# A change to a kernel

A Trainium2 kernel in raw Bass. Each change is traced through the code before it is run; then its result is given, and at the end why.

## The inputs

The reference program's inputs, by name, type and shape:

~~~text
x: float32 [64, 64, 16, 16]
L0_conv_gamma1: float32 [64]
L0_conv_beta1: float32 [64]
L0_conv_w1: float32 [64, 64, 3, 3]
L0_conv_gamma2: float32 [64]
L0_conv_beta2: float32 [64]
L0_conv_w2: float32 [64, 64, 3, 3]
L0_conv_pat: int32 [3, 3]
L0_ffn_router_w: float32 [8, 64]
L0_ffn_w1: float32 [8, 682, 64]
L0_ffn_w2: float32 [8, 64, 682]
L0_ffn_w3: float32 [8, 682, 64]
~~~

## The kernel

This version passes the check below. Parts that the changes do not touch are left out, as marked.

~~~python
from contextlib import ExitStack
import concourse.bass as bass
from concourse import mybir
ALU = mybir.AluOpType
ACT = mybir.ActivationFunctionType
AX = mybir.AxisListType
F32 = mybir.dt.float32
F32R = mybir.dt.float32r
BF16 = mybir.dt.bfloat16
I32 = mybir.dt.int32
RED_MAX = bass.bass_isa.ReduceOp.max
ROUND = 1.5 * 2.0 ** 23
LEVELS = 15.0
NOT_CHOSEN = -1e30
def conv_moe_kernel(nc, x, gamma1, beta1, w1, gamma2, beta2, w2, pat, router_w, ew1, ew2, ew3, out):
    N, C, H, W = x.shape
    E, HID, _ = ew1.shape
    HW = H * W
    HALF = N // 2
    S = 512
    IMG = S // HW
    NS = HALF * HW // S
    G = S // 128
    GH = 2 * G
    NP = NS // 2
    GP = 2 * GH
    TOK = N * HW
    TAPS = 9
    ROW = C + 2
    T = 512
    TH = T // 2
    REG = TOK + T
    DUMMY = E * REG
    SNAPS = (4, 6, 8, 12, NS)
    FULL = [(2 * TOK * n // NS - E * (T - 1)) // T // 2 * 2 for n in SNAPS]
    AHEAD = SNAPS[1] + 1
    NF = FULL[-1]
    NH = ((2 * TOK - NF * T) // TH + E - 1 + 1) // 2 * 2
    NT = NF + NH // 2
    NPAD = E * (TH // 128)
    HT = HID // 128
    HR = HID - HT * 128
    KT = HT + 1
    WST = (2 * HT + 1) * 128
    LV = len(SNAPS)
    TAIL3 = 64
    assert NS == 16 and C == 64 and E == 8 and KT == 6 and HR <= 64 and NT % 2 == 0 and NPAD % 4 == 0
    xv = x.rearrange("(h p i) c a b -> h p c i (a b)", h=2, i=2 * IMG)
    outv = out.rearrange("(h p i) c a b -> h p c i (a b)", h=2, i=2 * IMG)
    xs = nc.dram_tensor("expert_rows", [E * REG + TH, ROW], F32).ap()
    yout = nc.dram_tensor("result_rows", [2 * TOK, C], F32).ap()
    wsc = nc.dram_tensor("expert_w13", [E * 128, WST], F32).ap()
    w2sc = nc.dram_tensor("expert_w2", [E * 128, KT * C], F32).ap()
    with ExitStack() as ctx:
        def sb(name, shape, dt=F32):
            return ctx.enter_context(nc.sbuf_tensor(name, shape, dt))
        def sem(name):
            return ctx.enter_context(nc.semaphore(name))
        bank = [ctx.enter_context(nc.psum_tensor(f"bank{i}", [128, 512], F32)) for i in range(8)]
        ident = sb("ident", [128, 128])
# ... lines 61 to 64 left out
        before = sb("before", [128, 128], BF16)
# ... lines 66 to 110 left out
        lg = sb("logits", [128, NS, GH, E])
        top2 = sb("second_minus_first", [128, NS, GH])
# ... lines 113 to 116 left out
        mm = sb("route_pref", [128, GP])
# ... lines 118 to 123 left out
        gate = sb("gates", [128, 2, NS, GH])
        gsum = sb("gate_sum", [128, NS, GH])
        tm = sb("tile_map_work", [128, 8, LV, E])
        run = sb("tile_map_sums", [128, 2, 2 * LV * E])
        th = sb("half_map_work", [128, 6, E])
        tcol = sb("tile_map_col", [128, 5])
        twide = sb("tile_map_wide", [128, 2, 128])
        expert_of = sb("tile_expert", [128, 2, 128])
        tmap = sb("tile_map", [1, 4, 128], I32)
# ... lines 133 to 146 left out
        def carve(*shape):
            n = 1
            for d in shape:
                n *= d
            v = cb[:, free[0]:free[0] + n]
            free[0] += n
            assert free[0] <= NS * S
            if len(shape) == 1:
                return v
            names = "abc"[:len(shape)]
            return v.rearrange(f"p ({' '.join(names)}) -> p {' '.join(names)}",
                               **{names[i]: shape[i] for i in range(1, len(shape))})
# ... lines 159 to 168 left out
        RING = 4
# ... lines 170 to 225 left out
        ex_rdy = sem("exp_ready")
        ex_go = sem("exp_go")
        dummy_out = sem("dummy_out")
        map_rdy = sem("map_cols_ready")
        mapT_rdy = sem("map_turned")
        tmap_rdy = sem("tile_map_ready")
# ... lines 232 to 234 left out
        xr_in = [[sem(f"{n}_rows_in{u}") for u in range(2)] for n in ("tile", "second")]
        wt_in = [[sem(f"{n}_w_in{u}") for u in range(2)] for n in ("tile", "second")]
        split_rdy = sem("split_ready")
        xt_rdy = sem("xT_ready")
        xt_sb = sem("xT_copied")
        h1_rdy = sem("h1_ready")
        h3_rdy = sem("h3_ready")
        silu_rdy = sem("silu_ready")
        mul_rdy = sem("hidden_ready")
        w2_rdy = sem("w2_done")
        y_sb = sem("y_copied")
        ro_rdy = sem("rows_out_ready")
        yr_sb = sem("y_rows_ready")
        y_out = [sem(f"y_scatter{u}") for u in range(2)]
        yk_in = [sem(f"results_in{v}") for v in range(RING)]
        g0_rdy = sem("gated_first_ready")
        g2_rdy = sem("gated_second_ready")
        g1_rdy = sem("gated_sum_ready")
        fin_rdy = sem("sum_turned")
        o_rdy = sem("out_ready")
        o_out = sem("out_stored")
        passed = sem("passed")
        def wait_apart(eng, sem_, value):
            eng.wait_ge(sem_, value)
            eng.sem_inc(passed, 1)
        def stripe(t, s):
            return t[:, bass.ds(s * S, S)]
        def pipelined(eng, front, back, n):
            front(0, 0)
            front(1, 1)
            back(0, 0)
# ... lines 266 to 276 left out
        def pairs(eng, step):
            step(0, first=True)
            with eng.Fori(1, NP - 2) as p:
                step(p)
            step(NP - 2, last=2)
            step(NP - 1, last=1)
        def tiles(eng, tile):
            tile(0, 0, (0, 0, 0), first=True)
            tile(1, 1, (0, 0, 0))
            tile(2, 0, (0, 0, 0))
            tile(3, 1, (0, 0, 0))
            with eng.Fori(2, NF // 2 - 1) as pair_:
                j = 2 * pair_
                tile(j, 0, (0, 0, 0))
                tile(j + 1, 1, (0, 0, 0))
            tile(NF - 2, 0, (0, 0, 1))
            tile(NF - 1, 1, (0, 1, 1))
            with eng.Fori(NF // 2, NT // 2 - 1) as pair_:
                j = 2 * pair_
                tile(j, 0, (1, 1, 1))
                tile(j + 1, 1, (1, 1, 1))
            tile(NT - 2, 0, (1, 1, 1), last=2)
            tile(NT - 1, 1, (1, 1, 1), last=1)
# ... lines 300 to 303 left out
        def w_bank(b):
            return bank[6 + b % 2]
# ... lines 306 to 308 left out
        def gate_of(k, p):
            return gate[:, k, bass.ds(2 * p, 2), :].rearrange("p a g -> p (a g)").unsqueeze(2).broadcast_to([128, GP, C])
        NSMALL = 2 + 1 + 1
        block = ctx.enter_context(nc.Block())
        @block.sync
        def _(sp):
# ... lines 315 to 333 left out
            def weights_in(e):
                for k, w in enumerate((ew1, ew3)):
                    we = w.rearrange("e h c -> e (h c)")
                    sp.dma_start(wr[:, k, :, :].rearrange("p t c -> p (t c)"),
                                 we[bass.ds(e, 1), 0:HT * 128 * C].rearrange("a (p n) -> (a p) n", p=128)
                                 ).then_inc(w_in, 16)
                    sp.dma_start(wt[TAIL3 * k:TAIL3 * k + HR, :],
                                 we[bass.ds(e, 1), HT * 128 * C:HID * C].rearrange("a (p n) -> (a p) n", p=HR)
                                 ).then_inc(w_in, 16)
            def weights2_in(e):
                sp.dma_start(wr2[:], ew2[bass.ds(e, 1), :, :].rearrange("a c h -> (a c) h")).then_inc(w2_in, 16)
            def weights_out(e):
                sp.dma_start(wsc[bass.ds(e * 128, 128), :], wstk[:].bitcast(F32)).then_inc(w_out, 16)
                sp.dma_start(w2sc[bass.ds(e * 128, 128), :], w2s[:].rearrange("p k c -> p (k c)")).then_inc(w_out, 16)
# ... lines 348 to 357 left out
            sp.wait_ge(dummy_out, 16)
            sp.wait_ge(tmap_rdy, 1)
            sp.wait_ge(w_out, 32 * E)
            def scattered(stripes):
                for u in range(2):
                    sp.wait_ge(scat[u], 16 * 2 * GH * (stripes // 2))
            def load_rows(j, u, two=0):
                sp.wait_ge(split_rdy, j + 1)
                n = T >> two
                for i in range(1 + two):
                    at = tmap[0:1, two, bass.ds(2 * j - 2 * NF + i if two else j, 1)]
                    src = sp.value_load(at, min_val=0, max_val=DUMMY if two else DUMMY - T)
                    sp.dma_start(xrow[u][:, 2 * i:2 * i + n // 128, :],
                                 xs[bass.ds(src, n), :].rearrange("(p g) c -> p g c", g=n // 128)
                                 ).then_inc(xr_in[i][u], 16)
            def load_weights(j, u, two=0, first=False):
                for i in range(1 + two):
                    at = tmap[0:1, 2 + two, bass.ds(2 * j - 2 * NF + i if two else j, 1)]
                    exp = sp.value_load(at, min_val=0, max_val=(E - 1) * 128)
                    if not first and i == 0:
                        sp.wait_ge(h1_rdy, KT * j - KT)
                    sp.dma_start(wbuf[i][u].bitcast(F32), wsc[bass.ds(exp, 128), :]).then_inc(wt_in[i][u], 16)
                    if not first and i == 0:
                        sp.wait_ge(w2_rdy, KT // 2 * j - KT // 2 + 2)
                    sp.dma_start(w2buf[i][u].rearrange("p k c -> p (k c)"), w2sc[bass.ds(exp, 128), :]
                                 ).then_inc(wt_in[i][u], 16)
            scattered(SNAPS[0])
            for u in range(2):
                load_rows(u, u)
                load_weights(u, u, first=True)
            for u in range(2):
                load_rows(2 + u, u)
            for level in range(LV):
                if level:
                    scattered(SNAPS[level])
                with sp.Fori(FULL[level - 1] // 2 - 1 if level else 1, FULL[level] // 2 - 1) as pair_:
                    j = 2 * pair_
                    for u in range(2):
                        load_weights(j + u, u)
                        load_rows(j + u + 2, u)
            for u in range(2):
                sp.wait_ge(pad_out[u], 16 * NPAD // 2)
            for u in range(2):
                load_weights(NF - 2 + u, u)
                load_rows(NF + u, u, two=1)
            with sp.Fori(NF // 2, NT // 2 - 1) as pair_:
                j = 2 * pair_
                for u in range(2):
                    load_weights(j + u, u, two=1)
                    load_rows(j + u + 2, u, two=1)
            for u in range(2):
                load_weights(NT - 2 + u, u, two=1)
            for u in range(2):
                sp.wait_ge(y_out[u], 64 * (NT // 2))
            def results(p, v):
                sp.wait_ge(fin_rdy, 2 * p + 2)
                for k in range(2):
                    sp.dma_start(yk[k][v].rearrange("q (i n) -> q i n", i=2),
                                 yout[bass.ds(p * 4 * S + k * TOK, 4 * S), :]
                                 .rearrange("(i q g) c -> q i (g c)", i=2, g=GH)).then_inc(yk_in[v], 16)
# ... lines 418 to 422 left out
        def _(pool):
            def made(ins, n=[0]):
                n[0] += 1
                ins.then_inc(p_step, 1)
                pool.wait_ge(p_step, n[0])
            made(nc.gpsimd.memset(ident[:], 0.0))
            made(nc.gpsimd.affine_select(out=ident[:], in_=ident[:], compare_op=ALU.not_equal, fill=1.0,
# ... lines 430 to 446 left out
            ins.then_inc(zero_p, 1)
            pool.wait_ge(wm_rdy, 1)
            made(nc.gpsimd.partition_all_reduce(wmax_all[:], wmax[:], C, RED_MAX))
            P = nc.gpsimd
            made(P.tensor_copy(patf[:], pati[:]))
            made(P.tensor_scalar(wrec[:], wmax_all[:], 2.0, None, ALU.mult))
            pool.sem_inc(wma_rdy, 1)
            pool.wait_ge(wrec_rdy, 1)
            for k in range(2):
                made(P.tensor_scalar(wc[:, k, :], wc[:, k, :], wrec[:, k:k + 1], 0.5, ALU.mult, ALU.add))
# ... lines 457 to 464 left out
            with pool.Fori(0, NS) as s:
                pool.wait_ge(y_rdy, s + 2)
                nc.gpsimd.tensor_tensor(stripe(xb, s), stripe(xb, s), stripe(yb, s), ALU.add).then_inc(x_res, 1)
            def stage(s, u):
                wait_apart(pool, slot_rdy, s + 1)
                if not isinstance(s, int) or s >= 2:
                    wait_apart(pool, scat[u], (s - u) * 128)
                nc.gpsimd.tensor_copy(rows[u][:], rows_all[:, bass.ds(s, 1)].rearrange("p a g r -> p (a g r)"))
                nc.gpsimd.tensor_copy(slot[u][:], slot_all[:, bass.ds(s, 1)].rearrange("p a k -> p (a k)")
                                      ).then_inc(staged, 1)
                wait_apart(pool, staged, s + 1)
            def scatter(u, k):
                for g in range(GH):
                    nc.gpsimd.indirect_dma_start(
                        xs, bass.IndirectOffsetOnAxis(ap=slot[u][:, k * GH + g:k * GH + g + 1], axis=0),
                        rows[u][:, g * ROW:g * ROW + ROW], None).then_inc(scat[u], 16)
            def scatter_stripe(s, u):
                stage(s, u)
                scatter(u, 0)
                scatter(u, 1)
# ... lines 485 to 491 left out
            def scatter_y(j, u):
                wait_apart(pool, yr_sb, j + 3)
                for g in range(4):
                    nc.gpsimd.indirect_dma_start(
                        yout, bass.IndirectOffsetOnAxis(ap=destc[u][:, g:g + 1], axis=0),
                        yrow[u][:, g, :], None, bounds_check=2 * TOK - 1, oob_is_err=False
                    ).then_inc(y_out[u], 16)
            def scatter_pad(n, u):
                if not isinstance(n, int) or n >= 2:
                    pool.wait_ge(pad_out[u], (n - u) * 8)
                nc.gpsimd.tensor_copy(pads[u][:], padi_flat[:, bass.ds(n, 1)]).then_inc(pad_cp, 1)
                wait_apart(pool, pad_cp, n + 1)
                nc.gpsimd.indirect_dma_start(
                    xs, bass.IndirectOffsetOnAxis(ap=pads[u][:], axis=0),
                    pad_rows[:, 0, :], None).then_inc(pad_out[u], 16)
            def four_tiles(j, s, u):
                stage(s, u)
                scatter(u, 0)
                scatter_y(j, 0)
                scatter_y(j + 1, 1)
                scatter(u, 1)
                scatter_y(j + 2, 0)
                scatter_y(j + 3, 1)
# ... lines 515 to 519 left out
            padi_flat = padi[:].rearrange("p i e -> p (i e)")
            pool.wait_ge(padi_rdy, 1)
            J0, J1 = 4 * late, 4 * late + NPAD // 2
            assert J1 < NF - 2
            def pads_and_tiles(n, j):
                for v in range(2):
                    scatter_pad(n + 2 * v, 0)
                    scatter_pad(n + 2 * v + 1, 1)
                    scatter_y(j + v, v)
            pads_and_tiles(0, J0)
            with pool.Fori(1, NPAD // 4) as turn:
                pads_and_tiles(4 * turn, J0 + 2 * turn)
            with pool.Fori(J1 // 2, NT // 2) as pair_:
                j = 2 * pair_
                for u in range(2):
                    scatter_y(j + u, u)
            def gate2(p, v):
                pool.wait_ge(yk_in[v], (p - v) * (32 // RING) + 32)
                y = yk[1][v].rearrange("p (g c) -> p g c", g=GP)
                nc.gpsimd.tensor_tensor(y, y, gate_of(1, p), ALU.mult).then_inc(g2_rdy, 1)
            with pool.Fori(0, NP // RING) as turn:
                for v in range(RING):
                    gate2(RING * turn + v, v)
        @block.scalar
        def _(act):
            act.sem_inc(c1_rdy, 2)
            act.sem_inc(x1_kept, 2)
            act.sem_inc(y_sb, 1)
            act.wait_ge(small_in, 16 * NSMALL)
            nc.scalar.activation(wc[:], wc[:], ACT.Tanh).then_inc(th_rdy, 1)
            def square(p, v):
                for u in range(2):
                    s = 2 * p + u
                    act.wait_ge(cen_rdy, s + 1)
                    if u == 0:
                        act.wait_ge(var_rdy, p + 1)
                    nc.scalar.activation(sq[:, u, :], cen_ps[v][u][:], ACT.Square).then_inc(sq_rdy, 1)
                    nc.scalar.activation(stripe(yb, s), cen_ps[v][u][:], ACT.Copy).then_inc(y_cen, 1)
            def sd(p, v):
                act.wait_ge(sd_rdy, 2 * p + 1)
                nc.scalar.activation(st[:, 1, :], st[:, 0, :], ACT.Sqrt).then_inc(sd_rdy, 1)
            pipelined(act, square, sd, NP)
            def affine(l, s, u):
                act.wait_ge(qp_rdy, s + l * NS + 1)
                nc.scalar.activation(qt[u][:], stripe(cb if l else yb, s), ACT.Relu,
                                     bias=aff[:, l, 1:2], scale=aff[:, l, 0:1]).then_inc(q_rdy, 1)
            def keep_conv1(s, u):
                act.wait_ge(cv_rdy, s + 3)
                nc.scalar.activation(stripe(cb, s), conv_ps[u][:], ACT.Copy).then_inc(c1_rdy, 1)
# ... lines 569 to 575 left out
            def squares(p):
                for u in range(2):
                    s = 2 * p + u
                    act.wait_ge(x1_rdy, s + 3)
                    nc.scalar.activation(stripe(xb, s), x1[u][:], ACT.Copy).then_inc(x1_kept, 1)
                for u in range(2):
                    act.wait_ge(rT_rdy, 2 * p + u + 1)
                    nc.scalar.activation(sq[:, u, :], rT_ps[u][:], ACT.Square).then_inc(rs_rdy, 1)
            def route(p, first=False, last=0):
                act.wait_ge(rsd_rdy, 2 * p + 1)
                nc.scalar.activation(st[:, 1, :], st[:, 0, :], ACT.Sqrt).then_inc(rsd_rdy, 1)
# ... lines 587 to 607 left out
            act.wait_ge(ex_go, 1)
            nc.scalar.activation(lg[:], lg[:], ACT.Exp).then_inc(ex_rdy, 1)
            nc.scalar.activation(top2[:], top2[:], ACT.Exp).then_inc(ex_rdy, 1)
            def silu(j, k):
                m = 128 if k < HT else HR
                act.wait_ge(h1_rdy, KT * j + k + 1)
                nc.scalar.activation(sbuf[k % 3][0:m, :], h1_ps[k % 3][0:m, :], ACT.Silu).then_inc(silu_rdy, 1)
            def copy_xT(j, u, part):
                if part == 0:
                    act.wait_ge(xt_rdy, j + 1)
                    nc.scalar.activation(xT[0][u][:], turn_ps[:], ACT.Copy)
                    nc.scalar.activation(xT[1][u][0:C, :], turn_ps[C:2 * C, :], ACT.Copy)
                else:
                    nc.scalar.activation(xT[1][u][C:2 * C, :], turn_ps[0:C, :], ACT.Copy).then_inc(xt_sb, 1)
            def copy_y(j, u):
                act.wait_ge(w2_rdy, KT // 2 * j + KT // 2 + 2)
                act.wait_ge(ro_rdy, j + 1)
                nc.scalar.activation(ysb[u], y_ps[:], ACT.Copy).then_inc(y_sb, 1)
            def tile(j, u, two, first=False, last=0):
                if not first:
                    copy_y(j - 1, 1 - u)
# ... lines 629 to 644 left out
            def store(p):
                act.wait_ge(o_rdy, 2 * p + 6)
                for h in range(2):
                    act.dma_start(outv[h, bass.ds(p, 1)].rearrange("a c i p -> (a c) i p"),
                                  xb[64 * h:64 * h + 64, bass.ds(2 * S * p, 2 * S)]
                                  .rearrange("c (i p) -> c i p", i=2 * IMG)).then_inc(o_out, 16)
# ... lines 651 to 653 left out
        def _(dve):
            class Chain:
                base = 0
                def begin(self, n=0, per=0):
                    self.at, self.k, self.per = n, 0, per
                    return self
                def __call__(self, ins, *between):
                    self.k += 1
                    ins.then_inc(self.sem, 1)
                    for work in between:
                        work()
                    dve.wait_ge(self.sem, self.base + self.at * self.per + self.k)
                def end(self):
                    assert self.k == self.per, self.k
            def chain(name):
                c = Chain()
                c.sem = sem(name)
                return c
            V = nc.vector
# ... lines 673 to 698 left out
            dve.wait_ge(th_rdy, 1)
            V.tensor_reduce(wmax[:], wc[:], AX.X, ALU.max, apply_absolute_value=True).then_inc(wm_rdy, 1)
            one(V.tensor_reduce(rwm[:], rw[:], AX.X, ALU.add))
            one(V.tensor_scalar(rwm[:], rwm[:], -1.0 / C, None, ALU.mult))
            V.tensor_scalar(rwc[:, 0, :], rw[:], rwm[:, 0:1], None, ALU.add)
            V.tensor_scalar(rwc[:, 1, :], rw[:], rwm[:, 0:1], None, ALU.add).then_inc(rr_rdy, 1)
            def rstd(c, *between):
                var, sd_, r, w = (st[:, k] for k in range(4))
                fill = [(f,) for f in between] + [()] * (4 - len(between))
                c(V.reciprocal(r, sd_), *fill[0])
                c(V.tensor_tensor(w, var, r, ALU.mult), *fill[1])
                c(V.tensor_tensor(w, w, r, ALU.mult), *fill[2])
                c(V.tensor_scalar(w, w, -0.5, 1.5, ALU.mult, ALU.add), *fill[3])
                c(V.tensor_tensor(r, r, w, ALU.mult))
            ln = chain("vector_layernorm")
            def spread(p, v):
                c = ln.begin(p, 5)
                dve.wait_ge(var_rdy, p + 2)
                V.tensor_scalar(st[:, 0, :], var_ps[v][:, 0:GP], 1e-6, None, ALU.add).then_inc(sd_rdy, 1)
                dve.wait_ge(sd_rdy, 2 * p + 2)
                rstd(c)
                dve.wait_ge(bc_rdy, 2 * p + 2)
                V.tensor_copy(wide[:], st[:, 2, :].unsqueeze(2).broadcast_to([128, GP, C])).then_inc(rstd_rdy, 1)
                c.end()
            def norm(p, v):
                for u in range(2):
                    s = 2 * p + u
                    dve.wait_ge(bc_rdy, s + 3)
                    dve.wait_ge(y_cen, s + 1)
                    V.tensor_tensor(stripe(yb, s), stripe(yb, s), bc_ps[u][:], ALU.mult).then_inc(y_rdy, 1)
                for u in range(2):
                    s = 2 * p + u
                    dve.wait_ge(y_rdy, s + 2)
                    V.bn_stats(bn[:, 0, bass.ds(s, 1), :].rearrange("p a n -> p (a n)"), stripe(yb, s))
            dve.wait_ge(wma_rdy, 1)
            V.reciprocal(wrec[:], wrec[:]).then_inc(wrec_rdy, 1)
            pipelined(dve, spread, norm, NP)
            dve.wait_ge(zero_p, 1)
# ... lines 737 to 742 left out
            V.tensor_copy(rwt[0:64, 0:E], bank[7][0:64, 0:E])
            V.tensor_copy(rwt[64:128, E:2 * E], bank[7][64:128, 0:E]).then_inc(rwt_rdy, 1)
            def batch_norm(l, of):
                one(V.bn_aggr(mv[:, l, :], bn[:, l].rearrange("p s n -> p (s n)")))
# ... lines 747 to 765 left out
                V.scalar_tensor_tensor(aff[:, l, 1:2], gb[:, 2 * l + 1:2 * l + 2], LEVELS, t[:, 3:4],
                                       ALU.mult, ALU.subtract).then_inc(aff_rdy, 1)
            q_chain = chain("vector_quant")
            def quant_round(l, s, u):
                dve.wait_ge(q_rdy, s + l * NS + 1)
                V.tensor_scalar(qt[u][:], qt[u][:], LEVELS, ROUND, ALU.min, ALU.add).then_inc(q_chain.sem, 1)
            def quant_pad(l, s, u):
                dve.wait_ge(q_chain.sem, s + l * NS + 1)
                dve.wait_ge(cv_rdy, s + l * NS + 1)
                V.tensor_scalar(qpad[u][:, :, 1:H + 1, 1:W + 1],
                                qt[u][:].rearrange("p (i a b) -> p i a b", i=IMG, a=H), -ROUND, None,
                                ALU.add).then_inc(qp_rdy, 1)
            def quantise(l, s, u):
                quant_round(l, s, u)
                quant_pad(l, s, u)
            b_chain = chain("vector_conv1_stats")
            def stats1(s, u):
                dve.wait_ge(c1_rdy, s + 3)
                c = b_chain.begin(s, 1)
                c(V.bn_stats(bn[:, 1, bass.ds(s, 1), :].rearrange("p a n -> p (a n)"), stripe(cb, s)))
                c.end()
# ... lines 787 to 793 left out
            def add_conv(p, u):
                s = 2 * p + u
                dve.wait_ge(cv_rdy, s + NS + 3)
                dve.wait_ge(x_res, NS)
                dve.wait_ge(x1_kept, s + 1)
                dve.wait_ge(lg_rdy, p + 1)
                V.scalar_tensor_tensor(x1[u][:], conv_ps[u][:], 1.0 / (LEVELS * LEVELS), stripe(xb, s),
                                       ALU.mult, ALU.add).then_inc(x1_rdy, 1)
            def of_pair(t, p):
                v = t[:, bass.ds(2 * p, 2)]
                return v.rearrange("p a g e -> p (a g) e") if len(t.shape) == 4 else v.rearrange("p a g -> p (a g)")
            def route(p, first=False, last=0):
                c = r_chain.begin(p, 21)
                wideof = lambda a, n: a.unsqueeze(2).broadcast_to([128, a.shape[1], n])
# ... lines 808 to 810 left out
                def high():
                    dve.wait_ge(w_in, 64 * p + 64)
                    V.tensor_copy(wsp[:, 0:2 * HT, 0, :], wr_)
                    V.tensor_copy(wsp[:, 2 * HT, 0, :], wt[:]).then_inc(ws_rdy, 1)
                def low(n):
                    def work():
                        dve.wait_ge(ws_rdy, 2 * p + 1)
                        a = slice(4 * n, min(4 * n + 4, 2 * HT))
                        ins = V.tensor_tensor(wsp[:, a, 1, :], wr_[:, a], wsp[:, a, 0, :].bitcast(F32), ALU.subtract)
                        if 4 * n + 4 >= 2 * HT:
                            V.tensor_tensor(wsp[:, 2 * HT, 1, :], wt[:], wsp[:, 2 * HT, 0, :].bitcast(F32), ALU.subtract
                                            ).then_inc(ws_rdy, 1)
                    return work
                def norm_rows(u):
                    def work():
                        rows_s = rows_all[:, bass.ds(2 * p + u, 1)].rearrange("p a g r -> p (a g) r")
                        ins = V.tensor_tensor(rows_s[:, :, 0:C], rT_ps[u][:].rearrange("p (g c) -> p g c", c=C),
                                              wideof(st[:, 2, GH * u:GH * u + GH], C), ALU.mult)
                        if u == 1:
                            ins.then_inc(rn_rdy, 1)
                    return work
# ... lines 832 to 877 left out
            pairs(dve, route)
            V.memset(mm[:], 0.0).then_inc(ex_go, 1)
            for level, n in enumerate(SNAPS):
                one(V.tensor_copy(counts[:, level, :], bases[:, n // 2 - 1, :]))
# ... lines 882 to 887 left out
            V.tensor_copy(padi[:], padf[:]).then_inc(padi_rdy, 1)
            one(V.tensor_scalar(tmp, cnt, -(T / 2 - 0.5), 1.0 / T, ALU.add, ALU.mult))
            one(V.tensor_scalar(cum, tmp, ROUND, -ROUND, ALU.add, ALU.add))
            V.memset(begin[:, 0, :], 0.0)
            one(V.tensor_copy(begin[:, 1:LV, :], cum[:, 0:LV - 1, :]))
            one(V.tensor_tensor(tiles_of, cum, begin, ALU.subtract))
            Z = LV * E
            def less_before(out_, of):
                n = of.shape[1]
                one(V.tensor_copy(run[:, 0, Z:Z + n], of))
                step, at = 1, 0
                while step < n:
                    one(V.tensor_tensor(run[:, 1 - at, Z:Z + n], run[:, at, Z:Z + n],
                                        run[:, at, Z - step:Z - step + n], ALU.add))
                    step, at = 2 * step, 1 - at
                one(V.tensor_tensor(out_, of, run[:, at, Z:Z + n], ALU.subtract))
            less_before(flat(tmp), flat(tiles_of))
            rest, first, nh, ah, inh, less = (th[:, k] for k in range(6))
            one(V.tensor_scalar(first, tmp[:, LV - 1, :], float(NF), 0.0, ALU.add, ALU.max))
            one(V.tensor_tensor(first, first, tiles_of[:, LV - 1, :], ALU.min))
            one(V.tensor_tensor(first, first, begin[:, LV - 1, :], ALU.add))
            one(V.tensor_scalar(first, first, float(T), None, ALU.mult))
            one(V.tensor_tensor(rest, cnt[:, LV - 1, :], first, ALU.subtract))
            one(V.tensor_scalar(nh, rest, TH / 2 - 0.5, 1.0 / TH, ALU.add, ALU.mult))
            one(V.tensor_scalar(nh, nh, ROUND, -ROUND, ALU.add, ALU.add))
            less_before(less, nh)
            def place(a_, in_t, less_, n_of, start, rows_, reg, exps, col):
                one(V.tensor_scalar(a_, less_, tile_no[:, 0:1], None, ALU.add))
                one(V.tensor_tensor(in_t, a_, n_of, ALU.is_lt))
                one(V.scalar_tensor_tensor(in_t, a_, 0.0, in_t, ALU.is_ge, ALU.mult))
                one(V.scalar_tensor_tensor(a_, a_, float(rows_), start, ALU.mult, ALU.add))
                one(V.tensor_tensor(a_, a_, reg, ALU.add))
                one(V.tensor_tensor(a_, a_, in_t, ALU.mult))
                one(V.tensor_reduce(tcol[:, col:col + 1], a_, AX.X, ALU.add))
                if col:
                    one(V.tensor_reduce(tcol[:, 4:5], in_t, AX.X, ALU.add))
                one(V.tensor_tensor(in_t, in_t, exps, ALU.mult))
                one(V.tensor_reduce(tcol[:, 2 + col:3 + col], in_t, AX.X, ALU.add))
            one(V.tensor_scalar(begin, begin, float(T), None, ALU.mult))
            place(flat(a), flat(in_), flat(tmp), flat(tiles_of), flat(begin), T, flat(region[:]),
                  flat(expert_no[:]), 0)
            place(ah, inh, less, nh, first, TH, region[:, 0, :], expert_no[:, 0, :], 1)
            one(V.tensor_scalar(tcol[:, 4:5], tcol[:, 4:5], -float(DUMMY), float(DUMMY), ALU.mult, ALU.add))
            V.tensor_tensor(tcol[:, 1:2], tcol[:, 1:2], tcol[:, 4:5], ALU.add)
            V.tensor_copy(twide[:], tcol[:, 2:4].unsqueeze(2).broadcast_to([128, 2, 128])).then_inc(map_rdy, 1)
            dve.wait_ge(mapT_rdy, 1)
            V.tensor_scalar(expert_of[:].rearrange("p a n -> p (a n)"), bank[5][:, 256:512], -1.0, float(E),
                            ALU.mult, ALU.add)
            V.tensor_copy(tmap[:, 0:2, :].rearrange("p a n -> p (a n)"), bank[5][0:1, 0:256])
            V.tensor_scalar(tmap[:, 2:4, :].rearrange("p a n -> p (a n)"), bank[5][0:1, 256:512], 128.0, None,
                            ALU.mult).then_inc(tmap_rdy, 1)
            g0, g1 = gate[:, 0], gate[:, 1]
            dve.wait_ge(ex_rdy, 2)
            one(V.tensor_reduce(gsum[:], lg[:], AX.X, ALU.add))
            one(V.reciprocal(g0, gsum[:]))
            one(V.tensor_tensor(g1, top2[:], g0, ALU.mult))
            one(V.scalar_tensor_tensor(gsum[:], g0, 1e-9, g1, ALU.add, ALU.add))
            one(V.reciprocal(gsum[:], gsum[:]))
            for k in range(2):
                one(V.tensor_tensor(gate[:, k], gate[:, k], gsum[:], ALU.mult))
            d_chain = chain("vector_split")
            def split(j, u, two=0):
                c = d_chain.begin(j, 2)
                dve.wait_ge(xr_in[0][u], (j - u) * 8 + 16)
                if two:
                    dve.wait_ge(xr_in[1][u], (j - NF - u) * 8 + 16)
                if not isinstance(j, int) or j >= 2:
                    dve.wait_ge(xt_rdy, j - 1)
                xr = xrow[u][:, :, 0:C]
                n = 4 >> two
                for i in range(1 + two):
                    at = bass.ds(2 * j - 2 * NF + i if two else j, 1)
                    ins = V.tensor_scalar(second[u][:, n * i:n * i + n], xrow[u][:, n * i:n * i + n, C + 1],
                                          expert_of[:, two, at], float(TOK), ALU.not_equal, ALU.mult)
                c(ins)
                V.tensor_tensor(dest_all[:, bass.ds(j, 1), :].rearrange("p a g -> p (a g)"), second[u][:],
                                xrow[u][:, :, C], ALU.add)
                c(V.tensor_copy(hl[u][:, :, 0, :].bitcast(F32R), xr))
                V.tensor_tensor(hl[u][:, :, 1, :], xr, hl[u][:, :, 0, :], ALU.subtract).then_inc(split_rdy, 1)
                c.end()
            def hidden(j, u, k):
                n = KT * j + k
                m = 128 if k < HT else HR
                dve.wait_ge(silu_rdy, n + 1)
                if k < HT:
                    dve.wait_ge(h3_rdy, HT * j + k + 1)
                    h3 = h3_ps[k % 3][:]
                else:
                    h3 = h1_ps[k % 3][TAIL3:TAIL3 + HR, :]
                dve.wait_ge(w2_rdy, KT // 2 * j + k // 2 + 1)
                V.tensor_tensor(hbuf[(2 * u + k) % 4][0:m, :], sbuf[k % 3][0:m, :], h3, ALU.mult).then_inc(mul_rdy, 1)
            def rows_out(j, u):
                dve.wait_ge(ro_rdy, j + 3)
                if not isinstance(j, int) or j >= 2:
                    dve.wait_ge(y_out[u], (j - u) * 32)
                V.tensor_copy(destc[u][:], dest_all[:, bass.ds(j, 1), :].rearrange("p a g -> p (a g)"))
                V.tensor_reduce(yrow[u], turn_ps[:].rearrange("p (g h c) -> p g c h", g=4, h=2), AX.X, ALU.add
                                ).then_inc(yr_sb, 1)
            def tile(j, u, two, first=False, last=0):
                for k in range(2, KT):
                    hidden(j, u, k)
                    if k == 4:
                        if not last:
                            split(j + 2, u, two[2])
                        if not first:
                            rows_out(j - 1, 1 - u)
                if last != 1:
                    hidden(j + 1, 1 - u, 0)
                    hidden(j + 1, 1 - u, 1)
            split(0, 0)
            split(1, 1)
            hidden(0, 0, 0)
            hidden(0, 0, 1)
            tiles(dve, tile)
            rows_out(NT - 1, 1)
            def gate1(p, v):
                dve.wait_ge(yk_in[v], (p - v) * (32 // RING) + 32)
                y = yk[0][v].rearrange("p (g c) -> p g c", g=GP)
                V.tensor_tensor(y, y, gate_of(0, p), ALU.mult).then_inc(g0_rdy, 1)
            def add(p, v):
                for u in range(2):
                    s = 2 * p + u
                    dve.wait_ge(fin_rdy, s + 9)
                    V.tensor_tensor(stripe(xb, s), stripe(xb, s), fin_ps[v % 2][u][:], ALU.add).then_inc(o_rdy, 1)
            def both(p, v):
                dve.wait_ge(g2_rdy, p + 1)
                dve.wait_ge(g0_rdy, p + 1)
                V.tensor_tensor(yk[0][v], yk[0][v], yk[1][v], ALU.add).then_inc(g1_rdy, 1)
            with dve.Fori(0, NP // RING) as turn:
                for v in range(RING):
                    gate1(RING * turn + v, v)
# ... lines 1019 to 1023 left out
        def _(pe):
# ... lines 1025 to 1032 left out
            def centred(p, v):
                for u in range(2):
                    s = 2 * p + u
                    pe.wait_ge(x_in[v], (p - v) * 16 + 32)
                    if not isinstance(p, int) or p >= 2:
                        pe.wait_ge(y_cen, s - 3)
                    mm(cen_ps[v][u][:], centre[:], stripe(xb, s), start=True, stop=True).then_inc(cen_rdy, 1)
            def var(p, v):
                pe.wait_ge(sq_rdy, 2 * p + 2)
                for g in range(2 * G):
                    ins = mm(var_ps[v][:, 2 * g:2 * g + 2],
                             sq[:].rearrange("p u n -> p (u n)")[:, 128 * g:128 * g + 128], half_col[:],
                             start=True, stop=True)
                ins.then_inc(var_rdy, 1)
            def spread(p):
                pe.wait_ge(rstd_rdy, p + 1)
                for u in range(2):
                    if not isinstance(p, int) or p >= 1:
                        pe.wait_ge(y_rdy, 2 * p + u)
                    for g in range(G):
                        ins = mm(bc_ps[u][:, 128 * g:128 * g + 128],
                                 wide[:].rearrange("p g c -> p (g c)")[:, S * u + 128 * g:S * u + 128 * g + 128],
                                 ident[:], start=True, stop=True)
                    ins.then_inc(bc_rdy, 1)
            def step(p, v):
                if not isinstance(p, int) or p < NP - 2:
                    centred(p + 2, v)
                if not isinstance(p, int) or p < NP - 1:
                    var(p + 1, 1 - v)
                spread(p)
# ... lines 1063 to 1080 left out
            pe.wait_ge(rr_rdy, 1)
            nc.tensor.transpose(bank[7][:, 0:E], rwc[:].rearrange("e d c -> e (d c)"), ident[0:E, 0:E]).then_inc(rT2, 1)
            pe.wait_ge(wb_rdy, 2)
            def pair_up(l):
                pe.wait_ge(agg_rdy, l + 1)
                mm(bank[6][:, 0:2], pair[:], mv2[:, l, :], start=True, stop=True).then_inc(pr_rdy, 1)
            def conv(l, s, u):
                pe.wait_ge(qp_rdy, s + l * NS + 3)
                if l == 0:
                    pe.wait_ge(c1_rdy, s + 1)
                else:
                    pe.wait_ge(x1_rdy, s + 1)
                for t in range(TAPS):
                    ky, kx = divmod(t, 3)
                    ins = mm(conv_ps[u][:], wblk[:, l, t, :], qpad[u][:, :, ky:ky + H, kx:kx + W],
                             start=t == 0, stop=t == TAPS - 1)
                ins.then_inc(cv_rdy, 1)
# ... lines 1098 to 1101 left out
            def turn_rows(p):
                pe.wait_ge(rn_rdy, p + 1)
                for u in range(2):
                    pe.wait_ge(x1_rdy, 2 * p + u + 3)
                    for g in range(G):
                        ins = mm(rT_ps[u][:, 128 * g:128 * g + 128], x1[u][:, 128 * g:128 * g + 128],
                                 centre[:], start=True, stop=True)
                    ins.then_inc(rT_rdy, 1)
                for u in range(2):
                    for g in range(G):
                        ins = mm(lg_ps[:, 16 * (G * u + g):16 * (G * u + g) + 16], x1[u][:, 128 * g:128 * g + 128],
                                 rwt[:], start=True, stop=True)
                ins.then_inc(lg_rdy, 1)
            def conv_pair(p):
                for u in range(2):
                    conv(1, 2 * p + u, u)
            def stack_weights(p):
# ... lines 1119 to 1131 left out
                nc.tensor.transpose(w_bank(3)[0:HR, C * HT:C * KT], wr2[:, HT * 128:HID],
                                    ident[0:C, 0:C]).then_inc(wt_ps, 1)
            def route(p, first=False, last=0):
                stack_weights(p)
                if last != 1:
                    turn_rows(p + 1)
                pe.wait_ge(ch_rdy, p + 2)
                mm(pos_ps, before[:], chosen[:].rearrange("p g e -> p (g e)"), start=True, stop=False)
                for g in range(GP):
                    n = GP - g
                    ins = mm(pos_ps[:, E * (g + 1):E * (GP + 1)].rearrange("p (g e) -> p g e", e=E), ones_bf[:],
                             chosen[:, g, :].unsqueeze(1).broadcast_to([128, n, E]), start=False, stop=g == GP - 1)
                ins.then_inc(pos_rdy, 1)
                if not last:
                    conv_pair(p + 2)
            conv_pair(0)
            turn_rows(0)
            conv_pair(1)
            pairs(pe, route)
            pe.wait_ge(map_rdy, 1)
            for i in range(2):
                mm(bank[5][0:1, 128 * i:128 * i + 128], tcol[:, i:i + 1], ident[:], start=True, stop=True)
                ins = mm(bank[5][:, 256 + 128 * i:384 + 128 * i], twide[:, i, :], ident[:], start=True, stop=True)
            ins.then_inc(mapT_rdy, 1)
            def turn(j, u, first=False):
                pe.wait_ge(split_rdy, j + 3)
                if not first:
                    pe.wait_ge(yr_sb, j)
                for g in range(4):
                    ins = nc.tensor.transpose(turn_ps[:, 128 * g:128 * g + 128],
                                              hl[u][:, g, :, :].rearrange("p d c -> p (d c)"), ident[:])
                ins.then_inc(xt_rdy, 1)
            def up(j, u, k, two=0):
                n = KT * j + k
                if k == 0:
                    pe.wait_ge(wt_in[0][u], (j - u) * 16 + 32)
                    if two:
                        pe.wait_ge(wt_in[1][u], (j - NF - u) * 16 + 32)
                    pe.wait_ge(xt_sb, j + 1)
                pe.wait_ge(mul_rdy, n + 1)
# ... lines 1172 to 1182 left out
            def down(j, u, k, two=0):
                if k == 0:
                    pe.wait_ge(y_sb, j + 1)
                wait_apart(pe, mul_rdy, KT * j + k + 5)
                for e in range(1 + two):
                    rows_ = slice(TH * e, TH * e + (T >> two))
                    for i in range(k, k + 2):
                        m = 128 if i < HT else HR
                        h = 64 * (i % 2)
                        ins = mm(y_ps[h:h + 64, rows_], w2buf[e][u][0:m, i, :], hbuf[(2 * u + i) % 4][0:m, rows_],
                                 start=i < 2 and e == 0, stop=i >= KT - 2 and e == two)
                ins.then_inc(w2_rdy, 1)
            def rows_out(j, u, last=False):
                pe.wait_ge(y_sb, j + 2)
                if not last:
                    pe.wait_ge(xt_sb, j + 3)
                else:
                    pe.wait_ge(yr_sb, j + 2)
                for g in range(4):
                    ins = nc.tensor.transpose(turn_ps[:, 128 * g:128 * g + 128], ysb[u][:, 128 * g:128 * g + 128],
                                              ident[:])
                ins.then_inc(ro_rdy, 1)
            def tile(j, u, two, first=False, last=0):
                if last != 1:
                    turn(j + 1, 1 - u, first)
# ... lines 1208 to 1224 left out
            def turn_back(p, v):
                pe.wait_ge(g1_rdy, p + 1)
                pe.wait_ge(o_rdy, 2 * p + 2)
                for u in range(2):
                    for g in range(G):
                        ins = nc.tensor.transpose(fin_ps[v % 2][u][:, 128 * g:128 * g + 128],
                                                  yk[0][v][:, S * u + 128 * g:S * u + 128 * g + 128], ident[:])
                    ins.then_inc(fin_rdy, 1)
# ... lines 1233 to 1235 left out
_INS = ['x', 'L0_conv_gamma1', 'L0_conv_beta1', 'L0_conv_w1', 'L0_conv_gamma2', 'L0_conv_beta2', 'L0_conv_w2',
        'L0_conv_pat', 'L0_ffn_router_w', 'L0_ffn_w1', 'L0_ffn_w2', 'L0_ffn_w3']
def kernel(**inputs):
# ... lines 1239 to 1244 left out
    for name in _INS:
        a = np.ascontiguousarray(inputs[name])
        arrays[f"in_{name}"] = a
        args.append(nc.dram_tensor(f"in_{name}", a.shape, mb.dt.from_np(a.dtype), kind="ExternalInput").ap())
    shape = inputs['x'].shape
    args.append(nc.dram_tensor("out_0", shape, mb.dt.from_np(np.dtype("float32")), kind="ExternalOutput").ap())
# ... lines 1251 to 1254 left out
~~~

## The check

Each version is built for the chip and then run in the instruction-level simulator with its race detector on. The run must end, and the outputs must be finite and agree with the reference within bounds. A version can fail by a data race, a semaphore race, a deadlock, NaN or inf, wrong values, a read of memory that it has not written, or a refusal by the build. The simulator fills memory that was never written with NaN and refuses most reads of bytes that still belong to an earlier tile.

## Change 1, to the kernel above

~~~diff
--- before.py
+++ after.py
@@ -31,9 +31,9 @@
     TH = T // 2
     REG = TOK + T
     DUMMY = E * REG
-    SNAPS = (4, 6, 8, 12, NS)
+    SNAPS = (4, 6, 8, 10, 12, 14, NS)
     FULL = [(2 * TOK * n // NS - E * (T - 1)) // T // 2 * 2 for n in SNAPS]
-    AHEAD = SNAPS[1] + 1
+    AHEAD = SNAPS[0] + 1
     NF = FULL[-1]
     NH = ((2 * TOK - NF * T) // TH + E - 1 + 1) // 2 * 2
     NT = NF + NH // 2
@@ -247,6 +247,7 @@
         yr_sb = sem("y_rows_ready")
         y_out = [sem(f"y_scatter{u}") for u in range(2)]
         yk_in = [sem(f"results_in{v}") for v in range(RING)]
+        gate_rdy = sem("gates_ready")
         g0_rdy = sem("gated_first_ready")
         g2_rdy = sem("gated_second_ready")
         g1_rdy = sem("gated_sum_ready")
@@ -395,6 +396,7 @@
                     for u in range(2):
                         load_weights(j + u, u)
                         load_rows(j + u + 2, u)
+            sp.wait_ge(tmap_rdy, 2)
             for u in range(2):
                 sp.wait_ge(pad_out[u], 16 * NPAD // 2)
             for u in range(2):
@@ -537,6 +539,7 @@
                 pool.wait_ge(yk_in[v], (p - v) * (32 // RING) + 32)
                 y = yk[1][v].rearrange("p (g c) -> p g c", g=GP)
                 nc.gpsimd.tensor_tensor(y, y, gate_of(1, p), ALU.mult).then_inc(g2_rdy, 1)
+            pool.wait_ge(gate_rdy, 1)
             with pool.Fori(0, NP // RING) as turn:
                 for v in range(RING):
                     gate2(RING * turn + v, v)
@@ -902,15 +905,6 @@
                     step, at = 2 * step, 1 - at
                 one(V.tensor_tensor(out_, of, run[:, at, Z:Z + n], ALU.subtract))
             less_before(flat(tmp), flat(tiles_of))
-            rest, first, nh, ah, inh, less = (th[:, k] for k in range(6))
-            one(V.tensor_scalar(first, tmp[:, LV - 1, :], float(NF), 0.0, ALU.add, ALU.max))
-            one(V.tensor_tensor(first, first, tiles_of[:, LV - 1, :], ALU.min))
-            one(V.tensor_tensor(first, first, begin[:, LV - 1, :], ALU.add))
-            one(V.tensor_scalar(first, first, float(T), None, ALU.mult))
-            one(V.tensor_tensor(rest, cnt[:, LV - 1, :], first, ALU.subtract))
-            one(V.tensor_scalar(nh, rest, TH / 2 - 0.5, 1.0 / TH, ALU.add, ALU.mult))
-            one(V.tensor_scalar(nh, nh, ROUND, -ROUND, ALU.add, ALU.add))
-            less_before(less, nh)
             def place(a_, in_t, less_, n_of, start, rows_, reg, exps, col):
                 one(V.tensor_scalar(a_, less_, tile_no[:, 0:1], None, ALU.add))
                 one(V.tensor_tensor(in_t, a_, n_of, ALU.is_lt))
@@ -926,25 +920,27 @@
             one(V.tensor_scalar(begin, begin, float(T), None, ALU.mult))
             place(flat(a), flat(in_), flat(tmp), flat(tiles_of), flat(begin), T, flat(region[:]),
                   flat(expert_no[:]), 0)
+            V.tensor_copy(twide[:, 0, :], tcol[:, 2:3].broadcast_to([128, 128])).then_inc(map_rdy, 1)
+            dve.wait_ge(mapT_rdy, 1)
+            V.tensor_scalar(expert_of[:, 0, :], bank[5][:, 128:256], -1.0, float(E), ALU.mult, ALU.add)
+            V.tensor_copy(tmap[:, 0, :], bank[5][0:1, 0:128])
+            V.tensor_scalar(tmap[:, 2, :], bank[5][0:1, 128:256], 128.0, None, ALU.mult).then_inc(tmap_rdy, 1)
+            rest, first, nh, ah, inh, less = (th[:, k] for k in range(6))
+            one(V.tensor_scalar(first, tmp[:, LV - 1, :], float(NF), 0.0, ALU.add, ALU.max))
+            one(V.tensor_tensor(first, first, tiles_of[:, LV - 1, :], ALU.min))
+            one(V.scalar_tensor_tensor(first, first, float(T), begin[:, LV - 1, :], ALU.mult, ALU.add))
+            one(V.tensor_tensor(rest, cnt[:, LV - 1, :], first, ALU.subtract))
+            one(V.tensor_scalar(nh, rest, TH / 2 - 0.5, 1.0 / TH, ALU.add, ALU.mult))
+            one(V.tensor_scalar(nh, nh, ROUND, -ROUND, ALU.add, ALU.add))
+            less_before(less, nh)
             place(ah, inh, less, nh, first, TH, region[:, 0, :], expert_no[:, 0, :], 1)
             one(V.tensor_scalar(tcol[:, 4:5], tcol[:, 4:5], -float(DUMMY), float(DUMMY), ALU.mult, ALU.add))
             V.tensor_tensor(tcol[:, 1:2], tcol[:, 1:2], tcol[:, 4:5], ALU.add)
-            V.tensor_copy(twide[:], tcol[:, 2:4].unsqueeze(2).broadcast_to([128, 2, 128])).then_inc(map_rdy, 1)
-            dve.wait_ge(mapT_rdy, 1)
-            V.tensor_scalar(expert_of[:].rearrange("p a n -> p (a n)"), bank[5][:, 256:512], -1.0, float(E),
-                            ALU.mult, ALU.add)
-            V.tensor_copy(tmap[:, 0:2, :].rearrange("p a n -> p (a n)"), bank[5][0:1, 0:256])
-            V.tensor_scalar(tmap[:, 2:4, :].rearrange("p a n -> p (a n)"), bank[5][0:1, 256:512], 128.0, None,
-                            ALU.mult).then_inc(tmap_rdy, 1)
-            g0, g1 = gate[:, 0], gate[:, 1]
-            dve.wait_ge(ex_rdy, 2)
-            one(V.tensor_reduce(gsum[:], lg[:], AX.X, ALU.add))
-            one(V.reciprocal(g0, gsum[:]))
-            one(V.tensor_tensor(g1, top2[:], g0, ALU.mult))
-            one(V.scalar_tensor_tensor(gsum[:], g0, 1e-9, g1, ALU.add, ALU.add))
-            one(V.reciprocal(gsum[:], gsum[:]))
-            for k in range(2):
-                one(V.tensor_tensor(gate[:, k], gate[:, k], gsum[:], ALU.mult))
+            V.tensor_copy(twide[:, 1, :], tcol[:, 3:4].broadcast_to([128, 128])).then_inc(map_rdy, 1)
+            dve.wait_ge(mapT_rdy, 2)
+            V.tensor_scalar(expert_of[:, 1, :], bank[5][:, 384:512], -1.0, float(E), ALU.mult, ALU.add)
+            V.tensor_copy(tmap[:, 1, :], bank[5][0:1, 256:384])
+            V.tensor_scalar(tmap[:, 3, :], bank[5][0:1, 384:512], 128.0, None, ALU.mult).then_inc(tmap_rdy, 1)
             d_chain = chain("vector_split")
             def split(j, u, two=0):
                 c = d_chain.begin(j, 2)
@@ -1000,6 +996,17 @@
             hidden(0, 0, 1)
             tiles(dve, tile)
             rows_out(NT - 1, 1)
+            g0, g1 = gate[:, 0], gate[:, 1]
+            dve.wait_ge(ex_rdy, 2)
+            one(V.tensor_reduce(gsum[:], lg[:], AX.X, ALU.add))
+            one(V.reciprocal(g0, gsum[:]))
+            one(V.tensor_tensor(g1, top2[:], g0, ALU.mult))
+            one(V.scalar_tensor_tensor(gsum[:], g0, 1e-9, g1, ALU.add, ALU.add))
+            one(V.reciprocal(gsum[:], gsum[:]))
+            for k in range(2):
+                ins = V.tensor_tensor(gate[:, k], gate[:, k], gsum[:], ALU.mult)
+            ins.then_inc(gate_rdy, 1)
+            dve.wait_ge(gate_rdy, 1)
             def gate1(p, v):
                 dve.wait_ge(yk_in[v], (p - v) * (32 // RING) + 32)
                 y = yk[0][v].rearrange("p (g c) -> p g c", g=GP)
@@ -1148,11 +1155,11 @@
             turn_rows(0)
             conv_pair(1)
             pairs(pe, route)
-            pe.wait_ge(map_rdy, 1)
             for i in range(2):
-                mm(bank[5][0:1, 128 * i:128 * i + 128], tcol[:, i:i + 1], ident[:], start=True, stop=True)
-                ins = mm(bank[5][:, 256 + 128 * i:384 + 128 * i], twide[:, i, :], ident[:], start=True, stop=True)
-            ins.then_inc(mapT_rdy, 1)
+                pe.wait_ge(map_rdy, i + 1)
+                mm(bank[5][0:1, 256 * i:256 * i + 128], tcol[:, i:i + 1], ident[:], start=True, stop=True)
+                mm(bank[5][:, 256 * i + 128:256 * i + 256], twide[:, i, :], ident[:], start=True, stop=True
+                   ).then_inc(mapT_rdy, 1)
             def turn(j, u, first=False):
                 pe.wait_ge(split_rdy, j + 3)
                 if not first:
~~~

### Trace

1. The diff, in order.
- Constants: `SNAPS` goes from five to seven entries, so `LV` is 7; `AHEAD` becomes 5. Shapes with `LV` grow: `tm`, `run`, and any left-out ones.
- New semaphore `gate_rdy`.
- SP: `sp.wait_ge(tmap_rdy, 2)` before the half tiles.
- Pool: `pool.wait_ge(gate_rdy, 1)` before `gate2`.
- Vector: the half-tile arithmetic moves behind the first `place`; map columns are turned and stored in two halves (`twide`, `expert_of`, `tmap`, `bank[5]`).
- Vector: the gate block moves behind `rows_out(NT - 1, 1)` and ends in `gate_rdy`.
- PE: two rounds of matmuls into `bank[5]`, each with its own `map_rdy` wait and `mapT_rdy` increment.

2. Constants. `S` is 512 and `NS` is 16, so `TOK` = 16384. `FULL` is (2048n − 4088)//512//2*2. For n = 4, 6, 8, 10, 12, 14, 16 this gives 8, 16, 24, 32, 40, 48, 56. `NF` stays 56, `NH` = (16 + 8)//2*2 = 24, `NT` = 68. The maximum map index, 55 for full tiles and 23 for halves, is inside 128. The asserts on `NT` and `NPAD` (16) hold.

3. The SP level loops. Level 0 runs pairs 1 and 2. The later ranges are (3,7), (7,11), (11,15), (15,19), (19,23), (23,27). They join without a gap; the last loads weights to 53 and rows to 55, and the lines after the loop take weights 54 and 55. The `counts` index `n // 2 - 1` is 4 for n = 10 and 6 for n = 14, below `NP` = 8.

4. Can the smaller `AHEAD` deadlock SP against Pool? Lines 515 to 519, with the loops and `late`, are left out; if stripe 5 + n goes with `four_tiles(4n, ...)`, the second half of its scatter stands behind `scatter_y(4n + 1)`. `scattered(6)` needs stripe 5, hence tile 1. At that point SP has loaded rows 0 to 7 and weights 0 to 5. Tile 1's `rows_out` is in the Vector's `tile(2)`, after `split(4, ...)`; row 4 and weights 2 and 3 are already requested. No cycle.
 Middle: `scattered(10)` needs stripe 9, n = 4, tile 17. Rows to 23 and weights to 21 are requested; `split(20)` and tile 18 suffice.
 Last: `scattered(16)` needs stripe 15, n = 10, tile 41. Rows to 47 and weights to 45 are requested. The slack is the same at every level.

5. The pads. With `late` = 16 − 5 = 11 (its definition is unseen), J0 = 44 and J1 = 52, and `assert J1 < NF - 2` compares 52 with 54: it holds. Pads 14 and 15 follow `scatter_y(50)`, which needs the Vector's `tile(51)` and `split(53)`. Rows to 55 and weights to 53 were requested before SP waits on `pad_out`, so that wait ends. Both 5 and 7 are odd, so slot parity is preserved.

6. Can `scat[u]` be met by the wrong increments at the new levels? A stripe adds 16 DMAs of 16, that is 256. `stage` waits `scat[u]` at `(s - u) * 128` before reusing the slot, so a later stripe of one parity starts only after the earlier one has fully landed. `scattered(10)` waits for 1280 on each, an exact stripe total. The Trainium skill's DMA page warns about shared semaphores of in-flight DMAs; the `stage` wait separates the stripes.

7. The first map round. `place(..., 0)` ends in `one(V.tensor_reduce(tcol[:, 2 + col:3 + col], ...))`, so `tcol` columns 0 and 2 are complete before `V.tensor_copy(twide[:, 0, :], ...)`. PE waits `map_rdy` 1, reads `tcol[:, 0:1]` and `twide[:, 0, :]`, and writes `bank[5]` columns 0:128 (one partition) and 128:256. The increment is on the second matmul; the PE page of the Trainium skill says matmuls complete in program order. The Vector reads 128:256 for `expert_of` and `tmap[:, 2, :]`, and 0:128 for `tmap[:, 0, :]`: layout and slices agree.

8. The second round on the same bank. Does PE write while the Vector still reads? PE waits `map_rdy` 2. The Vector makes that increment after the first-round reads, with many `one` waits between, each of which holds the queue until a later Vector instruction has finished. The PSUM page describes the Vector's queue as strict FIFO. So the reads are over and no bank collision arises. `start=True` clears bits of the bank, not data, and no sum is open. Columns 256:384 and 384:512 are read as `tmap[:, 1, :]`, `expert_of[:, 1, :]` and `tmap[:, 3, :]`, matching PE's `256 * i` offsets. `tcol[:, 1:2]` is written just before the `twide` copy that increments, on the same in-order engine; PE reads it afterwards.

9. Does PE stay blocked? PE waits for `map_rdy` 2 before tile work; the Vector reaches it needing only `mapT_rdy` 1. SP may start loads meanwhile, and nothing in this chain needs them. It closes.

10. Do SP's early reads touch the later `tmap` writes? With `two=0`, SP reads `tmap` rows 0 and 2; the Vector then writes rows 1 and 3. The first reads of 1 and 3 are `load_rows(NF + u, u, two=1)`, behind `sp.wait_ge(tmap_rdy, 2)`. Both increments are by the Vector in order, each on the last write of its half.

11. `first` after the reorder. Formerly (min + begin)·T; now `begin` has been multiplied by T and the new line computes first·T + begin. Equal. `tmp`, `tiles_of` and `cnt` are read after `place`, which writes only `a`, `in_` and `tcol`. The unpacking of `tm` is in lines left out, so distinct slots cannot be confirmed there; the eight slots of `tm` leave room. `place(ah, ...)` gets the same values as before.

12. `less_before` with n = 56: Z = 56, `run` is 112 wide, steps 1 to 32, and the lowest index is 56 − 32 = 24. The second call with n = 8 reads Z − 4 at lowest. The zero fill is left out.

13. `expert_of` is written without its own wait. Half 0 is followed by many `one` waits before `split(0, 0)`. Half 1 is first read in `split(56, 0, 1)`, after dozens of chain waits. Ordered.

14. The moved gates. `lg`, `top2`, `gate` and `gsum` are separate `sb` tensors, not carved from `cb`, so tile buffers do not overwrite them. `ex_rdy` reaches 2 on ACT long before. Each step uses `one`. The two final multiplies touch separate halves of `gate`; the increment is on the second, the Vector waits for it before `gate1`, and Pool waits before `gate2`. The first multiply finishes earlier in the FIFO. No printed line reads `gate` during the tiles.

15. Operand rules: `tcol[:, 3:4].broadcast_to([128, 128])` is a stride-zero read in SBUF; PSUM reads have one PSUM input each. `tm` grows by 512 bytes and `run` by 256 bytes per partition; the total cannot be formed from the printed lines. One semaphore is added to the many, and two levels of SP loops add some value loads.

16. Weighing: no fault was found. The riskiest new access is PE's second write into `bank[5]`, closed by `pe.wait_ge(map_rdy, i + 1)`; the riskiest schedule is `scattered(6)` behind tile 1, closed by rows and weights already requested. What remains is unseen space, registers and `late`. A pass is expected.

Verdict before the run: it passes the check (chance of passing: 84 in 100).

### Result

The version passed the check.

## Why change 1 passed

A near version failed with a data race:

~~~text
RaceCondition: Single-core race (core 0)
READ(gates) without proper synchronization with prior op WRITE(gates) which is DVE instruction #1443, but this READ is only synchronized with DVE instructions through #1436.
Prior Instruction I-5204 : DVE TensorTensor wait:S[vector_straight]>=93 out=[dt.float32@gates_set+128:[[256, 128], [1, 128]]] in=[dt.float32@gates_set+128:[[256, 128], [1, 128]], dt.float32@gate_sum_set:[[128, 128], [1, 128]]] op=AluOpType.mult  update:S[vector_straight]++1
[cut]
~~~

From that version to this one:

~~~diff
--- before.py
+++ after.py
@@ -248,4 +248,5 @@
         y_out = [sem(f"y_scatter{u}") for u in range(2)]
         yk_in = [sem(f"results_in{v}") for v in range(RING)]
+        gate_rdy = sem("gates_ready")
         g0_rdy = sem("gated_first_ready")
         g2_rdy = sem("gated_second_ready")
@@ -539,4 +540,5 @@
                 y = yk[1][v].rearrange("p (g c) -> p g c", g=GP)
                 nc.gpsimd.tensor_tensor(y, y, gate_of(1, p), ALU.mult).then_inc(g2_rdy, 1)
+            pool.wait_ge(gate_rdy, 1)
             with pool.Fori(0, NP // RING) as turn:
                 for v in range(RING):
@@ -1003,5 +1005,7 @@
             one(V.reciprocal(gsum[:], gsum[:]))
             for k in range(2):
-                one(V.tensor_tensor(gate[:, k], gate[:, k], gsum[:], ALU.mult))
+                ins = V.tensor_tensor(gate[:, k], gate[:, k], gsum[:], ALU.mult)
+            ins.then_inc(gate_rdy, 1)
+            dve.wait_ge(gate_rdy, 1)
             def gate1(p, v):
                 dve.wait_ge(yk_in[v], (p - v) * (32 // RING) + 32)
~~~

The place most likely to break is the move of the gates behind `rows_out(NT - 1, 1)`, because Pool reads them too, in `gate2` through `gate_of(1, p)`. In the kernel before the change they were computed ahead of the tiles, so Pool's later wait on `yr_sb` in `scatter_y` already covered them. After the move it does not: the last `yr_sb` increment comes before the gates.

The near version's message fits this. `gates_set+128` is `gate[:, 1]`, written by DVE #1443, and its update is on `vector_straight`, the counter of `one`, which no printed Pool line waits on. The read is ordered only through #1436. Seven Vector instructions make the gates, so #1436 is likely the reduction in `rows_out` that raises `yr_sb`. The message does not name the reader; it is likely an early `gate2`.

The passing version puts `gate_rdy` on the second multiply, and `pool.wait_ge(gate_rdy, 1)` stands before the `gate2` loop. `dve.wait_ge(gate_rdy, 1)` does the same for `gate1`. The rule that a read must be ordered after the write comes from the message; the Trainium skill's overview page says that engines are ordered only through semaphores. Behaviour on a chip: not run.

The trace in hindsight. Step 14 decided it: it quotes the move, the increment on the second multiply and both waits, which is what the near version lacked. Step 16 ranks the second write into `bank[5]` as riskiest, but the near version's race was on the gates.

Two statements are false. Step 10 names `load_rows(NF + u, u, two=1)` as the first read of rows 1 and 3 of `tmap`; it reads row 1 alone, and row 3 is first read by `load_weights(j + u, u, two=1)`, which also stands behind `sp.wait_ge(tmap_rdy, 2)`. Step 14: "Each step uses `one`"; of the seven gate instructions five use `one`, and the two multiplies share a single `gate_rdy` increment.

The other counts recompute: `NT` 68, ranges up to (23,27), J1 = 52 below 54, 512 and 256 bytes. Steps 4, 5, 11 and 12 rested partly on left-out lines (the Pool loops, `late`, the `tm` slots, the zero fill). The pass settles for the simulator that no deadlock, space refusal or wrong map came of them.

To carry over. When a block that produces data is moved later past the signal that had ordered it for another engine, list every engine that reads the data and check that each is ordered after the new last write, for example by a wait on an increment carried by that write or by a later compute instruction of the same engine.
